# A change to a kernel

A Trainium2 kernel in Tile for eight cores. Each change is traced through the code before it is run; then its result is given, and at the end why.

## The inputs

From the reference program:

~~~python
kernel_name = 'mk_perceiver_d1_seqx_r4_3a2d67'
~~~

The reference program's inputs, by name, type and shape, before any split over the cores:

~~~text
x: bfloat16 [64, 64, 256]
ctx_1024: bfloat16 [64, 256, 256]
L0_xattn_Wq: bfloat16 [256, 256]
L0_xattn_bq: bfloat16 [256]
L0_xattn_Wk: bfloat16 [256, 256]
L0_xattn_bk: bfloat16 [256]
L0_xattn_Wv: bfloat16 [256, 256]
L0_xattn_bv: bfloat16 [256]
L0_xattn_Wo: bfloat16 [256, 256]
L0_xattn_bo: bfloat16 [256]
L0_attn_w_qkv: bfloat16 [256, 768]
L0_attn_b_qkv: bfloat16 [768]
L0_attn_w_out: bfloat16 [256, 256]
L0_attn_b_out: bfloat16 [256]
L0_ffn_w_gate: bfloat16 [1024, 256]
L0_ffn_w_up: bfloat16 [1024, 256]
L0_ffn_w_down: bfloat16 [256, 1024]
~~~

## The kernel

This version passes the check below.

~~~python
from concourse import mybir, bass
import concourse.tile as tile
from concourse.masks import make_identity
BF = mybir.dt.bfloat16
F16 = mybir.dt.float16
F32 = mybir.dt.float32
AF = mybir.ActivationFunctionType
OP = mybir.AluOpType
AX = mybir.AxisListType
PSUM = bass.MemoryType.PSUM
MAGIC = 1536.0
NEG = -1.0e38
EPS = 1e-5
CORES = [list(range(8))]
def input_shard_spec():
    a = ("core_a", "core_b", "hbm")
    return {
        "x": (a, None, None),
        "ctx_1024": (a, None, None),
        "L0_ffn_w_gate": (a, None),
        "L0_ffn_w_up": (a, None),
        "L0_ffn_w_down": (None, a),
    }
def kernel(tc, ins, outs):
    nc = tc.nc
    with (
        tc.tile_pool(name="cst", bufs=1) as cst,
        tc.tile_pool(name="big", bufs=1) as big,
        tc.tile_pool(name="wk", bufs=2) as wk,
        tc.tile_pool(name="psS", bufs=2, space=PSUM) as psS,
        tc.tile_pool(name="psA", bufs=2, space=PSUM) as psA,
        tc.tile_pool(name="psC", bufs=2, space=PSUM) as psC,
    ):
        nc.scalar.preload_act_table_set("exp_and_others")
        x_sb = cst.tile([128, 4, 256], BF, name="x_sb")
        cT = cst.tile([128, 2, 2048], BF, name="cT")
        wT = cst.tile([128, 4, 2, 256], BF, name="wT")
        wqkv = cst.tile([128, 2, 768], BF, name="wqkv")
        wout = cst.tile([128, 2, 256], BF, name="wout")
        brow = cst.tile([12, 128], BF, name="brow")
        bo_b = cst.tile([128, 2, 256], BF, name="bo_b")
        wgu = cst.tile([128, 2, 256], BF, name="wgu")
        wdn = cst.tile([128, 2, 128], BF, name="wdn")
        def rows(ap):
            return ap.rearrange("(c p) f -> p c f", p=128)
        cv = ins["ctx_1024"][:, :, :].rearrange("b t f -> (b t) f")
        xv = rows(ins["x"][:, :, :].rearrange("b t f -> (b t) f"))
        ld = nc.sync.dma_start
        def ldw(i):
            n = ["Wq", "Wk", "Wv", "Wo"][i]
            nc.sync.dma_start_transpose(out=wT[:, i], in_=ins["L0_xattn_" + n][:, :])
        def ldc(g):
            nc.sync.dma_start_transpose(out=cT[:, :, 512 * g : 512 * g + 512], in_=cv[512 * g : 512 * g + 512, :])
        lda = nc.scalar.dma_start
        lda(out=x_sb[:], in_=xv)
        for i, (n, k) in enumerate([("L0_xattn_bq", 2), ("L0_xattn_bk", 2), ("L0_xattn_bv", 2), ("L0_attn_b_qkv", 6)]):
            lda(out=brow[2 * i : 2 * i + k, :], in_=ins[n][:].rearrange("(c p) -> c p", p=128))
        ldw(1)
        ldc(0)
        ldw(0)
        ldw(2)
        ldc(1)
        ldc(2)
        ldw(3)
        ldc(3)
        lda(out=wgu[:, 0], in_=ins["L0_ffn_w_gate"][:, :])
        lda(out=wgu[:, 1], in_=ins["L0_ffn_w_up"][:, :])
        lda(out=wdn[:], in_=rows(ins["L0_ffn_w_down"][:, :]))
        for i, n in enumerate(["L0_xattn_bo", "L0_attn_b_out"]):
            ld(out=bo_b[:, i], in_=ins[n][:].unsqueeze(0).to_broadcast([128, 256]))
        ld(out=wqkv[:], in_=rows(ins["L0_attn_w_qkv"][:, :]))
        ld(out=wout[:], in_=rows(ins["L0_attn_w_out"][:, :]))
        ident = cst.tile([128, 128], BF, name="ident")
        make_identity(nc, ident[:])
        ident16 = cst.tile([128, 128], F16, name="ident16")
        nc.vector.tensor_copy(ident16[:], ident[:])
        ones = cst.tile([128, 128], F32, name="ones")
        nc.vector.memset(ones[:], 1.0)
        mask8 = cst.tile([128, 8], F32, name="mask8")
        nc.vector.tensor_reduce(mask8[:], ident[:].rearrange("p (h e) -> p h e", e=16), axis=AX.X, op=OP.add)
        mask2 = cst.tile([128, 2], F32, name="mask2")
        nc.vector.tensor_reduce(mask2[:], mask8[:].rearrange("p (j h) -> p h j", h=2), axis=AX.X, op=OP.add)
        magic = cst.tile([128, 1], F32, name="magic")
        nc.vector.memset(magic[:], MAGIC)
        mhalf = cst.tile([128, 4], F32, name="mhalf")
        nc.vector.memset(mhalf[:], -0.5)
        vaug = big.tile([128, 16, 16, 17], BF, name="vaug")
        nc.vector.memset(vaug[:, :, :, 16:17], 1.0)
        vaug2 = big.tile([128, 4, 16, 17], BF, name="vaug2")
        nc.vector.memset(vaug2[:, :, :, 16:17], 1.0)
        def ln_stats(src, n, nm):
            st = wk.tile([128, n, 6], F32, name="st" + nm)
            mv = wk.tile([128, n, 2], F32, name="mv" + nm)
            ve = wk.tile([128, n], F32, name="ve" + nm)
            rs = wk.tile([128, n], F32, name="rs" + nm)
            for i in range(n):
                nc.vector.bn_stats(st[:, i], src[:, i])
            for i in range(n):
                nc.vector.bn_aggr(mv[:, i], st[:, i])
            nc.vector.tensor_scalar(ve[:], mv[:, :, 1], EPS, None, op0=OP.add)
            nc.gpsimd.tensor_tensor(rs[:], ve[:], mhalf[:, 0:n], op=OP.pow)
            return mv, rs
        def ln_T(src, n, dst, nm, pool):
            mv, rs = ln_stats(src, n, nm)
            xn = wk.tile([128, n, 256], BF, name="xn" + nm)
            for i in range(n):
                nc.vector.tensor_scalar(
                    xn[:, i], src[:, i], mv[:, i, 0:1], rs[:, i : i + 1], op0=OP.subtract, op1=OP.mult
                )
            pt = pool.tile([128, 2, n * 128], BF, name="pt" + nm, tag="m")
            for i in range(n):
                for c in range(2):
                    nc.tensor.transpose(pt[:, c, i * 128 : i * 128 + 128], xn[:, i, c * 128 : c * 128 + 128], ident[:])
            nc.vector.tensor_copy(dst, pt[:])
        bias = cst.tile([128, 12], F32, name="bias")
        BQ, BK, BV, BQ2, BK2, BV2 = 0, 2, 4, 6, 8, 10
        xnT = big.tile([128, 2, 512], BF, name="xnT")
        qbd = big.tile([128, 2, 2, 512], BF, name="qbd")
        kT = big.tile([128, 2, 2048], BF, name="kT")
        rec_all = big.tile([128, 16, 8], F32, name="rec_all")
        xb = big.tile([128, 4, 256], F32, name="xb")
        x1 = big.tile([128, 4, 256], F32, name="x1")
        x1b = big.tile([128, 4, 256], F32, name="x1b")
        x2 = big.tile([128, 4, 256], F32, name="x2")
        mine = big.tile([128, 4, 256], BF, name="mine")
        orow = cst.tile([128, 2, 256], F32, name="orow")
        bmask = cst.tile([128, 4, 2], F32, name="bmask")
        def q_blocks(dst, P, col, eng):
            for h in range(2):
                if eng is nc.vector:
                    eng.tensor_scalar(
                        dst[:, h], P, bias[:, col : col + 1], mask2[:, h : h + 1], op0=OP.add, op1=OP.mult
                    )
                else:
                    c = col if col < 2 else col - 4
                    eng.activation(
                        dst[:, h], P, AF.Identity, bias=bmask[:, c, h : h + 1], scale=mask2[:, h : h + 1]
                    )
        def prologue():
            ln_T(x_sb, 4, xnT[:], "a", psC)
            pb = psC.tile([128, 12], BF, name="pb", tag="m")
            nc.tensor.transpose(pb[:], brow[:], ident[0:12, 0:12])
            nc.vector.tensor_copy(bias[:], pb[:])
            for i, c in enumerate((0, 6)):
                nc.vector.tensor_tensor(
                    bmask[:, 2 * i : 2 * i + 2],
                    bias[:, c : c + 2].unsqueeze(2).to_broadcast([128, 2, 2]),
                    mask2[:].unsqueeze(1).to_broadcast([128, 2, 2]),
                    op=OP.mult,
                )
        def out_bias(i):
            W, bcol = ((wT[:, 3], BV), (wout, BV2))[i]
            bv_b = cst.tile([128, 2, 128], BF, name=f"bv_b{i}")
            for hg in range(2):
                nc.vector.tensor_scalar(bv_b[:, hg], ones[:], bias[:, bcol + hg : bcol + hg + 1], None, op0=OP.mult)
            pr = psC.tile([128, 256], F32, name="pr", tag="m")
            for hg in range(2):
                nc.tensor.matmul(pr[:], bv_b[:, hg], W[:, hg], start=hg == 0, stop=hg == 1)
            nc.vector.tensor_tensor(orow[:, i], pr[:], bo_b[:, i], op=OP.add)
        def q_proj(t0, n):
            for hg in range(2):
                pq = psC.tile([128, n], F32, name="pq", tag="m")
                for ic in range(2):
                    nc.tensor.matmul(
                        pq[:], wT[:, 0, ic, hg * 128 : hg * 128 + 128], xnT[:, ic, t0 : t0 + n], start=ic == 0, stop=ic == 1
                    )
                q_blocks(qbd[:, hg, :, t0 : t0 + n], pq[:], BQ + hg, nc.vector if hg == 0 else nc.scalar)
        cneg = cst.tile([128, 8, 64], BF, name="cneg")
        def add_rows():
            nc.gpsimd.memset(cneg[:], 0.0)
            for hf in range(2):
                nc.gpsimd.affine_select(
                    out=cneg[64 * hf : 64 * hf + 64],
                    in_=cneg[64 * hf : 64 * hf + 64],
                    compare_op=OP.is_ge,
                    fill=NEG,
                    base=0,
                    pattern=[[0, 8], [1, 64]],
                    channel_multiplier=-1,
                )
            for g in range(4):
                nc.gpsimd.tensor_tensor(xb[:, g], x_sb[:, g], orow[:, 0], op=OP.add)
        def normalize(v, slot, nm):
            on = wk.tile([128, 2, 8, 16], BF, name="on" + nm)
            nc.vector.reciprocal(rec_all[:, slot : slot + 2], v[:, :, :, 16])
            nc.vector.tensor_tensor(
                on[:],
                v[:, :, :, 0:16],
                rec_all[:, slot : slot + 2].unsqueeze(3).to_broadcast([128, 2, 8, 16]),
                op=OP.mult,
            )
            return on
        def out_T(on, nm):
            pt = psC.tile([128, 2, 128], BF, name="po" + nm, tag="m")
            for b in range(2):
                nc.tensor.transpose(pt[:, b], on[:, b].rearrange("p i e -> p (i e)"), ident[:])
            oT = wk.tile([128, 2, 128], BF, name="oT" + nm)
            nc.vector.tensor_copy(
                oT[:].rearrange("p h (b q) -> p h b q", b=2), pt[:].rearrange("p b (h q) -> p h b q", h=2)
            )
            return oT
        eS = {}
        def xa(g):
            for hg in range(2):
                pk = psA.tile([128, 512], F32, name="pk", tag="m")
                for ic in range(2):
                    nc.tensor.matmul(
                        pk[:], wT[:, 1, ic, hg * 128 : hg * 128 + 128], cT[:, ic, g * 512 : g * 512 + 512], start=ic == 0, stop=ic == 1
                    )
                nc.vector.tensor_scalar(
                    kT[:, hg, g * 512 : g * 512 + 512], pk[:], bias[:, BK + hg : BK + hg + 1], None, op0=OP.add
                )
            for b in range(2):
                pv = psA.tile([128, 2, 256], F32, name="pv", tag="m")
                for kc in range(2):
                    for ic in range(2):
                        nc.tensor.matmul(
                            pv[:, kc],
                            cT[:, ic, (4 * g + 2 * b + kc) * 128 : (4 * g + 2 * b + kc) * 128 + 128],
                            wT[:, 2, ic],
                            start=ic == 0,
                            stop=ic == 1,
                        )
                c0 = 4 * g + 2 * b
                dst, src = vaug[:, c0 : c0 + 2, :, 0:16], pv[:].rearrange("p k (h e) -> p k h e", e=16)
                if b == 0:
                    nc.scalar.copy(dst, src)
                else:
                    nc.vector.tensor_copy(dst, src)
        def xs(g):
            for b in range(2):
                bb = 2 * g + b
                for jp in range(2):
                    s = psS.tile([128, 2, 2, 2, 2, 64], F32, name="s", tag="S")
                    for kc in range(2):
                        for hg in range(2):
                            for jj in range(2):
                                r = 64 * jp + 32 * jj
                                nc.tensor.matmul(
                                    s[:, jj, kc, hg],
                                    kT[r : r + 32, hg, bb * 256 + kc * 128 : bb * 256 + kc * 128 + 128],
                                    qbd[r : r + 32, hg, :, bb * 64 : bb * 64 + 64],
                                    start=True,
                                    stop=True,
                                    tile_position=(r, 0),
                                )
                    e = wk.tile([128, 2, 2, 2, 2, 64], BF, name="e", tag="e", bufs=16)
                    nc.scalar.activation(e[:], s[:], AF.Exp, scale=0.25)
                    eS[bb, jp] = e
        def xc(g):
            po = psC.tile([128, 2, 8, 17], F32, name="po", tag="m")
            for b in range(2):
                bb = 2 * g + b
                for i in range(8):
                    for hg in range(2):
                        for kc in range(2):
                            nc.tensor.matmul(
                                po[64 * hg : 64 * hg + 64, b, i],
                                eS[bb, i // 4][:, (i // 2) % 2, kc, hg, i % 2],
                                vaug[:, 2 * bb + kc, 8 * hg + i],
                                start=kc == 0,
                                stop=kc == 1,
                            )
            on = normalize(po, 2 * g, "x")
            oT = out_T(on, "x")
            pw = psC.tile([128, 256], F32, name="pw", tag="m")
            for hg in range(2):
                nc.tensor.matmul(pw[:], oT[:, hg], wT[:, 3, hg], start=hg == 0, stop=hg == 1)
            nc.vector.tensor_tensor(x1[:, g], pw[:], xb[:, g], op=OP.add)
            nc.gpsimd.tensor_tensor(x1b[:, g], x1[:, g], orow[:, 1], op=OP.add)
        st2 = {}
        def sa(hf):
            yT = wk.tile([128, 2, 256], BF, name="yT")
            ln_T(x1[:, 2 * hf : 2 * hf + 2], 2, yT[:], "b", psA)
            k2 = wk.tile([128, 2, 256], BF, name="k2")
            qb2 = wk.tile([128, 2, 2, 256], BF, name="qb2")
            def proj(dst, f):
                for ic in range(2):
                    nc.tensor.matmul(dst, wqkv[:, ic, f * 128 : f * 128 + 128], yT[:, ic], start=ic == 0, stop=ic == 1)
            for hg, eng in ((0, nc.vector), (1, nc.scalar)):
                p = psC.tile([128, 256], F32, name="pq2", tag="m")
                proj(p[:], hg)
                q_blocks(qb2[:, hg], p[:], BQ2 + hg, eng)
            for hg, eng in ((0, nc.vector), (1, nc.scalar)):
                p = psA.tile([128, 256], F32, name="pk2", tag="m")
                proj(p[:], 2 + hg)
                b_ = bias[:, BK2 + hg : BK2 + hg + 1]
                if eng is nc.vector:
                    nc.vector.tensor_scalar(k2[:, hg], p[:], b_, None, op0=OP.add)
                else:
                    nc.scalar.activation(k2[:, hg], p[:], AF.Identity, bias=b_)
            for g in range(2):
                pv = psA.tile([128, 256], F32, name="pv2", tag="m")
                for ic in range(2):
                    nc.tensor.matmul(
                        pv[:], yT[:, ic, g * 128 : g * 128 + 128], wqkv[:, ic, 512:768], start=ic == 0, stop=ic == 1
                    )
                nc.scalar.copy(vaug2[:, 2 * hf + g, :, 0:16], pv[:].rearrange("p (h e) -> p h e", e=16))
            st2[hf] = (k2, qb2)
        def ss(hf, jp):
            k2, qb2 = st2[hf]
            s = psS.tile([128, 2, 2, 2, 2, 64], F32, name="s2", tag="S")
            for jj in range(2):
                nc.tensor.matmul(
                    s[:, jj].rearrange("p g a h q -> p (g a h q)"), ident[:], cneg[:].rearrange("p h q -> p (h q)"),
                    start=True, stop=False, skip_group_check=True,
                )
            for g in range(2):
                for hg in range(2):
                    for b in range(2):
                        t0 = g * 128 + b * 64
                        for jj in range(2):
                            r = 64 * jp + 32 * jj
                            nc.tensor.matmul(
                                s[64 * b : 64 * b + 64, jj, g, hg],
                                k2[r : r + 32, hg, t0 : t0 + 64],
                                qb2[r : r + 32, hg, :, t0 : t0 + 64],
                                start=False,
                                stop=True,
                                skip_group_check=True,
                                tile_position=(r, 64 * b),
                            )
            e = wk.tile([128, 2, 2, 2, 2, 64], BF, name="e2", tag="e", bufs=16)
            nc.scalar.activation(e[:], s[:], AF.Exp, scale=0.25)
            st2[hf, jp] = e
        def sc(hf, g):
            t = 2 * hf + g
            po = psS.tile([128, 2, 512], F32, name="po2", tag="S")
            pov = po[:, :, 0:136].rearrange("p b (i e) -> p b i e", e=17)
            for i in range(8):
                for b in range(2):
                    for hg in range(2):
                        nc.tensor.matmul(
                            pov[64 * hg : 64 * hg + 64, b, i],
                            st2[hf, i // 4][64 * b : 64 * b + 64, (i // 2) % 2, g, hg, i % 2],
                            vaug2[64 * b : 64 * b + 64, t, 8 * hg + i],
                            start=True,
                            stop=True,
                        )
            on = normalize(pov, 8 + 2 * t, "s")
            oT = out_T(on, "s")
            pw = psC.tile([128, 256], F32, name="pw2", tag="m")
            for hg in range(2):
                nc.tensor.matmul(pw[:], oT[:, hg], wout[:, hg], start=hg == 0, stop=hg == 1)
            nc.vector.tensor_tensor(x2[:, t], pw[:], x1b[:, t], op=OP.add)
        wmean = cst.tile([128, 4], F32, name="wmean")
        wall = big.tile([128, 8, 6, 128], BF, name="wall")
        wv3 = [wgu[:, 0], wgu[:, 1], wdn[:].rearrange("p c f -> p (c f)")]
        wparts = cst.tile([128, 8, 4], F32, name="wparts")
        def wx1():
            wsum = cst.tile([128, 4], F32, name="wsum")
            nc.vector.memset(wsum[:], 0.0)
            for i, v in enumerate(wv3):
                junk = wk.tile([128, 256], BF, name="junk")
                nc.scalar.activation(junk[:], v, AF.Abs, accum_out=wsum[:, i : i + 1])
            psum_w = psC.tile([128, 4], F32, name="psum_w", tag="m")
            nc.tensor.matmul(psum_w[:], ones[:], wsum[:], start=True, stop=True)
            wpart = cst.tile([128, 4], F32, name="wpart")
            nc.vector.tensor_scalar(wparts[:, 0], xnT[:, 0, 0:4], 0.0, None, op0=OP.mult)
            nc.vector.tensor_copy(wpart[:], psum_w[:])
            with tc.collective(replica_groups=CORES, shared_outs=[wparts[:]], sems=1) as cc:
                (r0,) = cc.sems
                inc = cc.remote_dma_broadcast_einops(wparts[:], wpart[:], remote_sem=r0, repeat="R p c -> S p R c")
                cc.wait_inc(r0, inc, acquire=[wparts[:]])
        def wx2():
            winv = cst.tile([128, 4], F32, name="winv")
            nc.vector.tensor_reduce(wmean[:], wparts[:].rearrange("p r c -> p c r"), axis=AX.X, op=OP.add)
            nc.vector.tensor_scalar(wmean[:], wmean[:], 1.0 / 262144.0, EPS, op0=OP.mult, op1=OP.max)
            nc.vector.reciprocal(winv[:], wmean[:])
            tern = cst.tile([128, 6, 128], BF, name="tern")
            tpos = cst.tile([128, 6, 128], BF, name="tpos")
            tneg = cst.tile([128, 6, 128], BF, name="tneg")
            for i, v in enumerate(wv3):
                for t, thr, op in ((tpos, 0.5, OP.is_gt), (tneg, -0.5, OP.is_lt)):
                    nc.vector.tensor_scalar(
                        t[:, 2 * i : 2 * i + 2].rearrange("p c f -> p (c f)"),
                        v,
                        winv[:, i : i + 1],
                        thr,
                        op0=OP.mult,
                        op1=op,
                    )
            nc.vector.tensor_tensor(tern[:], tpos[:], tneg[:], op=OP.subtract)
            pt6 = psC.tile([128, 6, 128], BF, name="pt6", tag="m")
            for k in range(6):
                nc.tensor.transpose(pt6[:, k], tern[:, k], ident[:])
            wmine = cst.tile([128, 6, 128], BF, name="wmine")
            nc.vector.tensor_copy(wmine[:], pt6[:])
            with tc.collective(replica_groups=CORES, shared_outs=[wall[:]], sems=1) as cc:
                (r0,) = cc.sems
                inc = cc.remote_dma_broadcast_einops(wall[:], wmine[:], remote_sem=r0, repeat="R p k c -> S p R k c")
                cc.wait_inc(r0, inc, acquire=[wall[:]])
        fst = {}
        def fa(g):
            mx = wk.tile([128, 10], F32, name="mx", bufs=4)
            mv, rs = ln_stats(x2[:, g : g + 1], 1, "c")
            yc = wk.tile([128, 256], F32, name="yc")
            nc.vector.tensor_scalar(yc[:], x2[:, g], mv[:, 0, 0:1], None, op0=OP.subtract)
            nc.vector.tensor_reduce(mx[:, 0:1], yc[:], axis=AX.X, op=OP.max, apply_absolute_value=True)
            nc.vector.tensor_scalar(mx[:, 0:1], mx[:, 0:1], rs[:, 0:1], EPS, op0=OP.mult, op1=OP.max)
            nc.vector.reciprocal(mx[:, 1:2], mx[:, 0:1])
            nc.vector.tensor_scalar(mx[:, 1:2], mx[:, 1:2], rs[:, 0:1], 127.0, op0=OP.mult, op1=OP.mult)
            yi = wk.tile([128, 256], F16, name="yi")
            nc.vector.tensor_scalar(yi[:], yc[:], mx[:, 1:2], MAGIC, op0=OP.mult, op1=OP.add)
            nc.gpsimd.tensor_scalar(mx[:, 2:4], wmean[:, 0:2], mx[:, 0:1], 1.0 / 127.0, op0=OP.mult, op1=OP.mult)
            pt = psC.tile([128, 2, 128], F16, name="pty", tag="m")
            for c in range(2):
                nc.tensor.transpose(pt[:, c], yi[:, c * 128 : c * 128 + 128], ident16[:])
            yT = wk.tile([128, 2, 128], BF, name="yT3")
            nc.vector.tensor_scalar(yT[:], pt[:], MAGIC, 127.0, op0=OP.subtract, op1=OP.min)
            fst[g] = (mx, yT)
        def fb(g):
            mx, yT = fst[g]
            h = wk.tile([128, 1024], BF, name="h")
            for hf in range(2):
                p = psS.tile([128, 2, 512], F32, name="pgu", tag="S")
                for m in range(2):
                    for ic in range(2):
                        nc.tensor.matmul(
                            p[:, m],
                            yT[:, ic],
                            wall[:, 4 * hf : 4 * hf + 4, 2 * m + ic],
                            start=ic == 0,
                            stop=ic == 1,
                        )
                sg = wk.tile([128, 512], BF, name="sg")
                up = wk.tile([128, 512], BF, name="up")
                nc.scalar.activation(sg[:], p[:, 0], AF.Silu, scale=mx[:, 2:3])
                nc.scalar.copy(up[:], p[:, 1])
                nc.vector.tensor_tensor(h[:, hf * 512 : hf * 512 + 512], up[:], sg[:], op=OP.mult)
                nc.vector.tensor_reduce(
                    mx[:, 7 + hf : 8 + hf], h[:, hf * 512 : hf * 512 + 512], axis=AX.X, op=OP.max, apply_absolute_value=True
                )
            nc.vector.tensor_tensor(mx[:, 7:8], mx[:, 7:8], mx[:, 8:9], op=OP.max)
            nc.vector.tensor_scalar(mx[:, 4:5], mx[:, 7:8], mx[:, 3:4], EPS, op0=OP.mult, op1=OP.max)
            nc.vector.reciprocal(mx[:, 5:6], mx[:, 4:5])
            nc.vector.tensor_scalar(mx[:, 5:6], mx[:, 5:6], mx[:, 3:4], 127.0, op0=OP.mult, op1=OP.mult)
            hi = wk.tile([128, 1024], F16, name="hi")
            nc.scalar.activation(hi[:], h[:], AF.Identity, bias=magic[:], scale=mx[:, 5:6])
            nc.gpsimd.tensor_scalar(mx[:, 6:7], wmean[:, 2:3], mx[:, 4:5], 1.0 / 127.0, op0=OP.mult, op1=OP.mult)
            fst[g] = (mx, hi)
        def fc(g):
            mx, hi = fst[g]
            pth = psA.tile([128, 8, 128], F16, name="pth", tag="m")
            for c in range(8):
                nc.tensor.transpose(pth[:, c], hi[:, c * 128 : c * 128 + 128], ident16[:])
            hT = wk.tile([128, 8, 128], BF, name="hT")
            nc.vector.tensor_scalar(hT[:], pth[:], MAGIC, 127.0, op0=OP.subtract, op1=OP.min)
            py = psA.tile([128, 256], F32, name="py", tag="m")
            for c in range(8):
                nc.tensor.matmul(py[:], hT[:, c], wall[:, c, 4:6].rearrange("p k c -> p (k c)"), start=c == 0, stop=c == 7)
            nc.vector.scalar_tensor_tensor(mine[:, g], py[:], mx[:, 6:7], x2[:, g], op0=OP.mult, op1=OP.add)
        ov = outs[0][:, :, :].rearrange("b t f -> (b t) f").rearrange("(r c p) f -> c p r f", p=128, c=4)
        def send(g):
            ev = big.tile([128, 8, 256], BF, name=f"every{g}")
            with tc.collective(replica_groups=CORES, shared_outs=[ev[:]], sems=1) as cc:
                (r0,) = cc.sems
                inc = cc.remote_dma_broadcast_einops(ev[:], mine[:, g], remote_sem=r0, repeat="R p f -> S p R f")
                cc.wait_inc(r0, inc, acquire=[ev[:]])
            nc.sync.dma_start(out=ov[g], in_=ev[:])
        prologue()
        q_proj(0, 256)
        xa(0)
        xs(0)
        q_proj(256, 256)
        xa(1)
        wx1()
        out_bias(0)
        out_bias(1)
        add_rows()
        xs(1)
        xc(0)
        wx2()
        xa(2)
        xs(2)
        xc(1)
        xa(3)
        sa(0)
        xs(3)
        xc(2)
        ss(0, 0)
        ss(0, 1)
        xc(3)
        sa(1)
        sc(0, 0)
        sc(0, 1)
        ss(1, 0)
        ss(1, 1)
        fa(0)
        sc(1, 0)
        fa(1)
        sc(1, 1)
        fb(0)
        fa(2)
        fb(1)
        fa(3)
        fc(0)
        send(0)
        fb(2)
        fc(1)
        send(1)
        fb(3)
        fc(2)
        send(2)
        fc(3)
        send(3)
~~~

## The check

Each version is built for the chip and then run in the instruction-level simulator with its race detector on. The run must end, and the outputs must be finite and agree with the reference within bounds. A version can fail by a data race, a semaphore race, a deadlock, NaN or inf, wrong values, a read of memory that it has not written, or a refusal by the build. The simulator fills memory that was never written with NaN and refuses most reads of bytes that still belong to an earlier tile. Tile gives a tile its slot at its first write; tiles of one tag take their slots in the order in which the code first writes them, while other ready work may be reordered; a deadlock over slots is found when the kernel is built. The race detector takes semaphore waits and drains, with what follows from them, as order. Queue order serves between TensorE's matmuls and transposes, except in the row-tile case below; on another engine it does not order a compute instruction's write after an earlier compute instruction's read, whatever the distance. It also counts as data races, when nothing orders them, two engines on one PSUM bank and 32-partition quadrant, reads included; two matmuls from different row tiles of one tiling mode into one bank and quadrant; and two Pool instructions in which different Q7 cores both read or both write the same 16 partitions, the cores being counted from each operand's start partition. A wait on an engine's compute instruction covers its earlier compute instructions. Most reads of SBUF or PSUM bytes last written under another tensor's name are refused, padding included.

## Change 1, to the kernel above

~~~diff
--- before.py
+++ after.py
@@ -27,9 +27,9 @@
         tc.tile_pool(name="cst", bufs=1) as cst,
         tc.tile_pool(name="big", bufs=1) as big,
         tc.tile_pool(name="wk", bufs=2) as wk,
-        tc.tile_pool(name="psS", bufs=2, space=PSUM) as psS,
+        tc.tile_pool(name="psS", bufs=3, space=PSUM) as psS,
         tc.tile_pool(name="psA", bufs=2, space=PSUM) as psA,
-        tc.tile_pool(name="psC", bufs=2, space=PSUM) as psC,
+        tc.tile_pool(name="psC", bufs=3, space=PSUM) as psC,
     ):
         nc.scalar.preload_act_table_set("exp_and_others")
         x_sb = cst.tile([128, 4, 256], BF, name="x_sb")
@@ -86,8 +86,10 @@
         nc.vector.memset(mhalf[:], -0.5)
         vaug = big.tile([128, 16, 16, 17], BF, name="vaug")
         nc.vector.memset(vaug[:, :, :, 16:17], 1.0)
-        vaug2 = big.tile([128, 4, 16, 17], BF, name="vaug2")
-        nc.vector.memset(vaug2[:, :, :, 16:17], 1.0)
+        vaug2 = big.tile([128, 4, 16, 2, 17], BF, name="vaug2")
+        nc.gpsimd.memset(vaug2[:], 0.0)
+        for b in range(2):
+            nc.gpsimd.memset(vaug2[64 * b : 64 * b + 64, :, :, b, 16:17], 1.0)
         def ln_stats(src, n, nm):
             st = wk.tile([128, n, 6], F32, name="st" + nm)
             mv = wk.tile([128, n, 2], F32, name="mv" + nm)
@@ -227,26 +229,24 @@
                     nc.scalar.copy(dst, src)
                 else:
                     nc.vector.tensor_copy(dst, src)
-        def xs(g):
-            for b in range(2):
-                bb = 2 * g + b
-                for jp in range(2):
-                    s = psS.tile([128, 2, 2, 2, 2, 64], F32, name="s", tag="S")
-                    for kc in range(2):
-                        for hg in range(2):
-                            for jj in range(2):
-                                r = 64 * jp + 32 * jj
-                                nc.tensor.matmul(
-                                    s[:, jj, kc, hg],
-                                    kT[r : r + 32, hg, bb * 256 + kc * 128 : bb * 256 + kc * 128 + 128],
-                                    qbd[r : r + 32, hg, :, bb * 64 : bb * 64 + 64],
-                                    start=True,
-                                    stop=True,
-                                    tile_position=(r, 0),
-                                )
-                    e = wk.tile([128, 2, 2, 2, 2, 64], BF, name="e", tag="e", bufs=16)
-                    nc.scalar.activation(e[:], s[:], AF.Exp, scale=0.25)
-                    eS[bb, jp] = e
+        def xs(g, b):
+            bb = 2 * g + b
+            for j in range(4):
+                s = psS.tile([128, 2, 2, 2, 64], F32, name="s", tag="S")
+                r = 32 * j
+                for kc in range(2):
+                    for hg in range(2):
+                        nc.tensor.matmul(
+                            s[:, kc, hg],
+                            kT[r : r + 32, hg, bb * 256 + kc * 128 : bb * 256 + kc * 128 + 128],
+                            qbd[r : r + 32, hg, :, bb * 64 : bb * 64 + 64],
+                            start=True,
+                            stop=True,
+                            tile_position=(r, 0),
+                        )
+                e = wk.tile([128, 2, 2, 2, 64], BF, name="e", tag="e", bufs=24)
+                nc.scalar.activation(e[:], s[:], AF.Exp, scale=0.25)
+                eS[bb, j] = e
         def xc(g):
             po = psC.tile([128, 2, 8, 17], F32, name="po", tag="m")
             for b in range(2):
@@ -256,7 +256,7 @@
                         for kc in range(2):
                             nc.tensor.matmul(
                                 po[64 * hg : 64 * hg + 64, b, i],
-                                eS[bb, i // 4][:, (i // 2) % 2, kc, hg, i % 2],
+                                eS[bb, i // 2][:, kc, hg, i % 2],
                                 vaug[:, 2 * bb + kc, 8 * hg + i],
                                 start=kc == 0,
                                 stop=kc == 1,
@@ -295,49 +295,47 @@
                     nc.tensor.matmul(
                         pv[:], yT[:, ic, g * 128 : g * 128 + 128], wqkv[:, ic, 512:768], start=ic == 0, stop=ic == 1
                     )
-                nc.scalar.copy(vaug2[:, 2 * hf + g, :, 0:16], pv[:].rearrange("p (h e) -> p h e", e=16))
+                for b, eng in ((0, nc.scalar.copy), (1, nc.vector.tensor_copy)):
+                    r = slice(64 * b, 64 * b + 64)
+                    eng(vaug2[r, 2 * hf + g, :, b, 0:16], pv[r].rearrange("p (h e) -> p h e", e=16))
             st2[hf] = (k2, qb2)
-        def ss(hf, jp):
+        def ss(hf, j):
             k2, qb2 = st2[hf]
-            s = psS.tile([128, 2, 2, 2, 2, 64], F32, name="s2", tag="S")
-            for jj in range(2):
-                nc.tensor.matmul(
-                    s[:, jj].rearrange("p g a h q -> p (g a h q)"), ident[:], cneg[:].rearrange("p h q -> p (h q)"),
-                    start=True, stop=False, skip_group_check=True,
-                )
+            s = psC.tile([128, 2, 2, 2, 64], F32, name="s2", tag="m")
+            nc.tensor.matmul(
+                s[:].rearrange("p g a h q -> p (g a h q)"), ident[:], cneg[:].rearrange("p h q -> p (h q)"),
+                start=True, stop=False, skip_group_check=True,
+            )
+            r = 32 * j
             for g in range(2):
                 for hg in range(2):
                     for b in range(2):
                         t0 = g * 128 + b * 64
-                        for jj in range(2):
-                            r = 64 * jp + 32 * jj
-                            nc.tensor.matmul(
-                                s[64 * b : 64 * b + 64, jj, g, hg],
-                                k2[r : r + 32, hg, t0 : t0 + 64],
-                                qb2[r : r + 32, hg, :, t0 : t0 + 64],
-                                start=False,
-                                stop=True,
-                                skip_group_check=True,
-                                tile_position=(r, 64 * b),
-                            )
-            e = wk.tile([128, 2, 2, 2, 2, 64], BF, name="e2", tag="e", bufs=16)
+                        nc.tensor.matmul(
+                            s[64 * b : 64 * b + 64, g, hg],
+                            k2[r : r + 32, hg, t0 : t0 + 64],
+                            qb2[r : r + 32, hg, :, t0 : t0 + 64],
+                            start=False,
+                            stop=True,
+                            skip_group_check=True,
+                            tile_position=(r, 64 * b),
+                        )
+            e = wk.tile([128, 2, 2, 2, 64], BF, name="e2", tag="e2", bufs=8)
             nc.scalar.activation(e[:], s[:], AF.Exp, scale=0.25)
-            st2[hf, jp] = e
+            st2[hf, j] = e
         def sc(hf, g):
             t = 2 * hf + g
-            po = psS.tile([128, 2, 512], F32, name="po2", tag="S")
-            pov = po[:, :, 0:136].rearrange("p b (i e) -> p b i e", e=17)
+            po = psC.tile([128, 8, 2, 17], F32, name="po2", tag="m")
             for i in range(8):
-                for b in range(2):
-                    for hg in range(2):
-                        nc.tensor.matmul(
-                            pov[64 * hg : 64 * hg + 64, b, i],
-                            st2[hf, i // 4][64 * b : 64 * b + 64, (i // 2) % 2, g, hg, i % 2],
-                            vaug2[64 * b : 64 * b + 64, t, 8 * hg + i],
-                            start=True,
-                            stop=True,
-                        )
-            on = normalize(pov, 8 + 2 * t, "s")
+                for hg in range(2):
+                    nc.tensor.matmul(
+                        po[64 * hg : 64 * hg + 64, i],
+                        st2[hf, i // 2][:, g, hg, i % 2],
+                        vaug2[:, t, 8 * hg + i],
+                        start=True,
+                        stop=True,
+                    )
+            on = normalize(po[:].rearrange("p i b e -> p b i e"), 8 + 2 * t, "s")
             oT = out_T(on, "s")
             pw = psC.tile([128, 256], F32, name="pw2", tag="m")
             for hg in range(2):
@@ -413,20 +411,22 @@
             mx, yT = fst[g]
             h = wk.tile([128, 1024], BF, name="h")
             for hf in range(2):
-                p = psS.tile([128, 2, 512], F32, name="pgu", tag="S")
+                ps = []
                 for m in range(2):
+                    p = psS.tile([128, 512], F32, name="pgu", tag="S")
                     for ic in range(2):
                         nc.tensor.matmul(
-                            p[:, m],
+                            p[:],
                             yT[:, ic],
                             wall[:, 4 * hf : 4 * hf + 4, 2 * m + ic],
                             start=ic == 0,
                             stop=ic == 1,
                         )
+                    ps.append(p)
                 sg = wk.tile([128, 512], BF, name="sg")
                 up = wk.tile([128, 512], BF, name="up")
-                nc.scalar.activation(sg[:], p[:, 0], AF.Silu, scale=mx[:, 2:3])
-                nc.scalar.copy(up[:], p[:, 1])
+                nc.scalar.activation(sg[:], ps[0][:], AF.Silu, scale=mx[:, 2:3])
+                nc.scalar.copy(up[:], ps[1][:])
                 nc.vector.tensor_tensor(h[:, hf * 512 : hf * 512 + 512], up[:], sg[:], op=OP.mult)
                 nc.vector.tensor_reduce(
                     mx[:, 7 + hf : 8 + hf], h[:, hf * 512 : hf * 512 + 512], axis=AX.X, op=OP.max, apply_absolute_value=True
@@ -461,39 +461,47 @@
         prologue()
         q_proj(0, 256)
         xa(0)
-        xs(0)
+        xs(0, 0)
+        xs(0, 1)
         q_proj(256, 256)
         xa(1)
+        xs(1, 0)
+        xc(0)
         wx1()
+        xs(1, 1)
         out_bias(0)
         out_bias(1)
         add_rows()
-        xs(1)
-        xc(0)
-        wx2()
         xa(2)
-        xs(2)
         xc(1)
-        xa(3)
         sa(0)
-        xs(3)
-        xc(2)
+        xs(2, 0)
+        xs(2, 1)
         ss(0, 0)
         ss(0, 1)
-        xc(3)
-        sa(1)
+        ss(0, 2)
+        ss(0, 3)
         sc(0, 0)
         sc(0, 1)
+        wx2()
+        xa(3)
+        xc(2)
+        xs(3, 0)
+        xs(3, 1)
+        xc(3)
+        fa(0)
+        sa(1)
+        fa(1)
         ss(1, 0)
         ss(1, 1)
-        fa(0)
+        ss(1, 2)
+        ss(1, 3)
         sc(1, 0)
-        fa(1)
         sc(1, 1)
+        fa(2)
+        fa(3)
         fb(0)
-        fa(2)
         fb(1)
-        fa(3)
         fc(0)
         send(0)
         fb(2)
~~~

### Trace

1. Hunks in the diff's order.
- Pools: psS goes from 2 to 3 bufs, psC from 2 to 3.
- `vaug2` becomes [128,4,16,2,17]. Pool memsets it to zero, and Pool writes its ones column per 64-partition half.
- `xs(g, b)`: one `s` tile per row tile j, shape [128,2,2,2,64]. Tag "e" has 24 bufs, and `eS[bb, j]` is the key.
- `xc`: index `eS[bb, i // 2][:, kc, hg, i % 2]`.
- `sa`: the `pv` copy is split, ACT on partitions 0-63 and DVE on 64-127.
- `ss(hf, j)`: `s2` moves to psC tag "m". Tag "e2" has 8 bufs.
- `sc`: `po2` moves to psC with shape [128,8,2,17], one K=128 matmul per (i, hg).
- `fb`: two one-bank `pgu` tiles per half.
- Schedule: many calls move, among them `xc(0)`, `wx2`, `sa(0)`, `fa` and `xa(3)`.

2. PSUM space. `s` and `s2` are 2·2·2·64 = 512 fp32 = 2048 B, one bank. `pgu` is 512 fp32, one bank. `po2` is 8·2·17·4 = 1088 B, one padded bank. The largest tile of psC is `pta`, 2·512 bf16 = 2048 B. Banks: 3 + 2 + 3 = 8, which is exactly what PSUM has.

3. Row tiles in `xs`. Could two row tiles meet in one bank? Each `s` takes matmuls with one r only (0, 32, 64 or 96). The fourth `s` (j=3) reuses the slot of j=0 only after `nc.scalar.activation(e[:], s[:], AF.Exp, scale=0.25)` has read it. The row tiles are thus separated by an ACT read.

4. The `e` slots. There are 8 bb × 4 = 32 tiles over 24 slots. `xs(2, 1)` fills number 24. `xs(3, 0)` and `xs(3, 1)` take numbers 25 to 32, in slots freed by `xc(0)`, which reads bb 0 and 1. For `xc` with i=5, hg=1, kc=0: `eS[bb, 2][:, 0, 1, 1]`. The old form was `eS[bb, 1][:, 0, 0, 1, 1]`, and jp=1, jj=0 is r=64, the same as j=2. Tag "e2" has exactly 8 tiles for 8 slots.

5. `ss`: the ident matmul with start=True writes all 512 columns on 128 partitions, setting every bit. Then eight matmuls from the one row tile r add with start=False. The Trainium skill's PSUM page says that a matmul without `first_mm` adds where the bit is set, so the mask survives.

6. `sc` arithmetic. The lhsT is `st2[hf, i // 2][:, g, hg, i % 2]`, [128, 64], and the rhs is `vaug2[:, t, 8 * hg + i]`, [128, 2, 17]. At column b=0 the rhs is zero on partitions 64-127, so only the keys of batch 0 contribute, with that batch's queries in the lhsT. The other factor is a finite exp, so zero times it is zero. `po[:].rearrange("p i b e -> p b i e")` gives `normalize` [128,2,8,17], as it needs. Each output is a single start=True matmul, so cleared bits of neighbours do no harm.

7. `vaug2` on Pool. Does the half memset at partition 64 race with the whole memset? Cores counted from the start partition give core 0 for 64-79 in the second and core 4 in the first. The bytes overlap in the ones column, a write after a write that Tile tracks. The same geometry stands in `add_rows`, where `affine_select` at 64 follows `nc.gpsimd.memset(cneg[:], 0.0)`, though there a read is involved as well. A wait between the memsets is therefore expected, with a little doubt left over. The split copy in `sa` puts ACT in quadrants 0-1 and DVE in quadrants 2-3 of `pv2`'s bank, so no bank × quadrant is shared.

8. `fb` and `fa` slots. Four `fa` calls now come before `fb(0)`, while `yT3` has 2 bufs. The third `yT3` waits for the matmuls of `fb(0)`. Do those need anything from `fa(2)`? `fb` takes psS, `h`, `sg`, `up` and `hi`; `fa` takes none of those. The stuck `pty` tiles of `fa(2)` and `fa(3)` hold two of three psC slots, and no later code takes psC. `fb(0)` can be issued ahead, so no cycle forms. `mx` has 4 bufs for 4 tiles.

9. Moved reads, in the new order: `xa(1)`, `xs(1, 0)`, `xc(0)`, `wx1()`, `xs(1, 1)`, `out_bias(0)`, `out_bias(1)`, `add_rows()`. What does `xc(0)` read? Its score tiles are bb 0 and 1, written by `xs(0, 0)` and `xs(0, 1)`. `vaug` chunks 0-3 come from `xa(0)`. `wT[:, 3]` comes from the load. Then:
`nc.vector.tensor_tensor(x1[:, g], pw[:], xb[:, g], op=OP.add)`
`nc.gpsimd.tensor_tensor(x1b[:, g], x1[:, g], orow[:, 1], op=OP.add)`

10. Who writes `xb`? Only `nc.gpsimd.tensor_tensor(xb[:, g], x_sb[:, g], orow[:, 0], op=OP.add)` in `add_rows`, which is traced after `xc(0)`. Who writes `orow[:, 1]`? Only `out_bias(1)`, also traced later. No memset or load touches either tile. Earlier, `add_rows()` came before `xs(1)` and `xc(0)`, so both had been written.

11. Can the scheduler mend this by reordering? Dependencies are recorded from the traced order. At `xc(0)` the access history of `xb` holds no write, so no read-after-write edge exists. The later write in `add_rows` becomes a write after that read and is held behind it. So `xb[:, 0]` is read before its writer on every schedule. With bufs=1 and a slot given only at first write, the read names a tile that holds nothing: NaN bytes, or bytes owned by nobody. The failure may be reported when the kernel is built or when it runs, but its substance is a read of unwritten memory.

12. Remaining moves. `xc(1)` to `xc(3)` follow `add_rows`. `sa(0)` follows `xc(1)`. `fa(0)` follows `wx2` (`wmean`) and `sc(0, 0)` (`x2`). `sa(1)` follows `xc(3)`. `fb(0)` follows `wx2` (`wall`). These are in order.

13. Weighing. The read of `xb[:, 0]` and `orow[:, 1]` in `xc(0)` ahead of their only writers is certain on every schedule and comes early. The Pool memset pair is a weaker doubt. The forecast is a failure by reading memory never written. A build-time complaint of another name is the main alternative, and a NaN report is the next.

Verdict before the run: it reads memory that it has not written, or goes out of bounds (chance of passing: 3 in 100).

### Result

The version read memory that it had not written, or went out of bounds.

~~~text
concourse.bass_interp.WorkerFailure: Worker process crashed during simulation: 1 (exit code 1), 2 (exit code 1), 3 (exit code 1), 4 (exit code 1), 5 (exit code 1), 6 (exit code 1), 7 (exit code 1), 8 (exit code 1)
Worker 1 raised RuntimeError: Attempt to read data for sbuf tensor xb_170 (id: 29) accessed memory that's uninitialized
(The other workers' errors are in this exception's `raised`, and on stderr.)
~~~

## Trying a fix

Steps 9 to 11 found it: the message's `xb_170` is `xb`, whose slice `xb[:, 0]` the moved `xc(0)` adds before `add_rows()`. A repair has to trace `xc(0)` after that call, which also puts `out_bias(1)`'s `orow[:, 1]` before its reader.

~~~diff
--- before.py
+++ after.py
@@ -467,5 +467,4 @@
         xa(1)
         xs(1, 0)
-        xc(0)
         wx1()
         xs(1, 1)
@@ -473,4 +472,5 @@
         out_bias(1)
         add_rows()
+        xc(0)
         xa(2)
         xc(1)
~~~

With `xc(0)` after `add_rows()`, both rows it adds have a traced writer, and `sa(0)` still finds `x1`. Tags "e" and "e2" keep their counts, since `xc(0)` and `xc(1)` still precede `xs(3, 0)`; no space total changes. What may have been hidden is the pair of overlapping Pool memsets of `vaug2`, whose cores differ on partitions 64-127, and the `yT3` wait in `fa(2)`. The build accepted the slots, so only the memsets weigh much. Chance of passing: 82 in 100.

The patched version passed the check.

The run confirms that tracing `xc(0)` after `add_rows()` cures the fault; the patched version was not run on a chip. The patch gives up the early place of `xc(0)`, ahead of `wx1()` and `xs(1, 1)`. Moving `out_bias(0)`, `out_bias(1)` and `add_rows()` directly ahead of `xc(0)` would, by the code, keep that place.

## Why change 1 failed

The deciding rule, that a tile must be written in traced order before it is read, comes from the code and the message. In the first kernel `out_bias(0)`, `out_bias(1)` and `add_rows()` stood before `xs(1)` and `xc(0)`, which protected both reads.

On a chip (not run) the same order would add whatever bytes lie in `xb[:, 0]` and `orow[:, 1]` into `x1` and `x1b`, so the harm is real by the code.

The trace in hindsight. The forecast was right, by the right cause. Steps 9 to 11 decided it. Recounted and correct: 3 + 2 + 3 = 8 banks, 32 `e` tiles over 24 slots, 8 `e2` tiles over 8 slots, four `fa` calls ahead of `fb(0)`. Step 7 rested on a guess that a wait stands between the Pool memsets, and step 8 on issuing ahead. The patched version keeps those lines and passes, so neither fails this check: a deadlock over slots would have been found at the build, and unordered Pool memsets by the race detector. Step 11 left open how the failure would be reported; it came as an error during the simulation, not as a refusal by the build.

To carry over. When calls are reordered in a traced kernel, list every tile the moved-up call reads, side operands such as `xb` and `orow` included, and confirm that each one's writer is still traced before it.
